# A change to a kernel

A Trainium2 kernel in raw Bass. Each change is traced through the code before it is run; then its result is given, and at the end why.

## The inputs

From the reference program:

~~~python
kernel_name = 'mk_xattn_ffn_d1_seqx_r8_d8fa98'
~~~

The reference program's inputs, by name, type and shape:

~~~text
x: float32 [32, 64, 512]
ctx_4096: float32 [32, 64, 512]
L0_xattn_Wq: float32 [512, 512]
L0_xattn_bq: float32 [512]
L0_xattn_Wk: float32 [512, 512]
L0_xattn_bk: float32 [512]
L0_xattn_Wv: float32 [512, 512]
L0_xattn_bv: float32 [512]
L0_xattn_interference: float32 [16, 4, 4]
L0_xattn_amp: float32 [1]
L0_xattn_Wo: float32 [512, 512]
L0_xattn_bo: float32 [512]
L0_ffn_qweight_gu: uint32 [64, 2752]
L0_ffn_qzeros_gu: uint32 [4, 344]
L0_ffn_scales_gu: float32 [4, 2752]
L0_ffn_g_idx_gu: int32 [512]
L0_ffn_qweight_down: uint32 [172, 512]
L0_ffn_qzeros_down: uint32 [10, 64]
L0_ffn_scales_down: float32 [10, 512]
L0_ffn_g_idx_down: int32 [1376]
~~~

## The kernel

This version passes the check below. Parts that the changes do not touch are left out, as marked.

~~~python
from contextlib import ExitStack
import concourse.bass as bass
from concourse import mybir
P = 128
F32 = mybir.dt.float32
F16 = mybir.dt.float16
BF16 = mybir.dt.bfloat16
I32 = mybir.dt.int32
U32 = mybir.dt.uint32
ALU = mybir.AluOpType
ACT = mybir.ActivationFunctionType
AX_X = mybir.AxisListType.X
ABSMAX = bass.bass_isa.ReduceOp.absmax
BATCH, SEQ, DM = 32, 64, 512
HEADS, SUP, DK = 16, 4, 8
INTER, GROUPS_GU, GROUPS_D = 1376, 4, 10
EPS = 1e-5
KB = DM // P
TOK = 256
TILES = TOK // P
NCHUNK = BATCH * SEQ // TOK
NB = TOK // SEQ
SLOTS = NB * HEADS // 4
FB = (INTER + P - 1) // P
UNITS = (FB + 1) // 2
VROW = 2 * 2 * DK + 1
LN_SCALE = 64.0
P_SCALE = 4096.0
TOP = 14
PASSES = ((0, 0), (0, 1), (1, 0))
OT_STEP = 10
T_ORDER = (["x2T0", "x2T1", "xT0", "xT1"] + [f"pT{s}" for s in range(OT_STEP)] + ["oT0"]
           + [f"pT{s}" for s in range(OT_STEP, SLOTS)] + ["oT1", "cT0", "cT1"])
T_USES = len(T_ORDER)
STEPS = SLOTS + 2
SLICES = 2 * STEPS
WORDER = (1, 2, 0, 3)
GU_COLS = [(h * INTER + c0, n) for h in range(2) for c0, n in ((0, 512), (512, 512), (1024, INTER - 1024))]
PIECES = [[(kb, False, c0, n) for c0, n in GU_COLS] for kb in range(KB)]
PIECES += [[(fb, True, 0, DM) for fb in range(f0, min(f0 + 4, FB))] for f0 in range(0, FB, 4)]
DQ_UNITS = [(i, unit) for i, piece in enumerate(PIECES) for unit in piece]
ND = len(DQ_UNITS)
PARTS = 3
def width(block):
    return min(P, INTER - P * block)
def reached(engine, semaphore, value):
    if isinstance(value, int) and value <= 0:
        return
    engine.wait_ge(semaphore, value)
def build(nc, x, ctx_in, Wq, bq, Wk, bk, Wv, bv, interference, amp, Wo, bo,
          qw_gu, qz_gu, sc_gu, gi_gu, qw_d, qz_d, sc_d, gi_d, out):
    with ExitStack() as stack:
        def sb(name, shape, dt):
            return stack.enter_context(nc.sbuf_tensor(name, shape, dt))
        def sem(name):
            return stack.enter_context(nc.semaphore(name))
        WT = sb("WT", [P, 4, 2, KB, DM], F16)
        WGU = sb("WGU", [P, 2, KB, 2 * INTER], F16)
        WD = sb("WD", [P, 2, FB, DM], F16)
# ... lines 60 to 62 left out
        bo_row = sb("bo_row", [P, DM], F32)
# ... lines 64 to 76 left out
        def carve(nbytes, dt, start=None):
            a = at[0] if start is None else start
            if start is None:
                at[0] += nbytes
            assert a % 4 == 0 and nbytes % 4 == 0 and a + nbytes <= arena_bytes, (a, nbytes)
            v = arena[:, a // 4:(a + nbytes) // 4]
            return v if dt == F32 else v.bitcast(dt)
        xin = carve(4096, F32).rearrange("p (t n) -> p t n", t=TILES)
# ... lines 85 to 93 left out
        vv_words = carve(NB * 2 * HEADS * VROW * 2, F32)
# ... lines 95 to 101 left out
        def carver(start):
            pos = [start]
            def take(nbytes, dt):
                pos[0] += nbytes
                return carve(nbytes, dt, pos[0] - nbytes)
            return take, pos
        take, pos = carver(setup_at)
        wraw = take(32768, F32).rearrange("p (w g n) -> p w g n", w=4, g=KB)
# ... lines 110 to 117 left out
        PIECE = 2 * INTER * 4
# ... lines 119 to 124 left out
        sc3_d = take(DM * 2, BF16)
# ... lines 126 to 128 left out
        def words(base, start, n):
            assert start + n <= base.shape[1]
            return base[:, start:start + n]
        sc3_gu = words(WD_f, 0, INTER).bitcast(BF16)
# ... lines 133 to 135 left out
        def temp(n):
            o[0] += n
            return words(WGU_f, o[0] - n, n)
        rest_gu, rest_d, scd = temp(2 * INTER), temp(DM), temp(DM)
# ... lines 140 to 144 left out
        bank = [stack.enter_context(nc.psum_tensor(f"bank{i}", [P, 512], F32)) for i in range(8)]
        SB, TB, JB, GB, UB = bank[0:2], bank[2:4], bank[4:6], bank[6], bank[7]
        MX = small[:, 0:10]
        MR = small[:, 10:20]
        BD = small[:, 20:31]
        PW = small[:, 31:42]
        SC = small[:, 42:53]
        IV = small[:, 53:64]
        KQ, KK, KV, KSM, KWO, KTANH, KH, KY = (small[:, 64 + i:65 + i] for i in range(8))
        T1, T2, T3, T4 = (small[:, 72 + i:73 + i] for i in range(4))
        MASK = small[:, 76:80]
        AMP = small[:, 80:81]
        GID = small[:, 81:82]
        NHALF = small[:, 82:83]
        BQR = small[:, 84:92]
        MXC = small[:, 92:92 + NCHUNK]
        GM = small[:, 100:101]
        S = {n: sem(n) for n in (
            *(f"w_loaded{w}" for w in range(4)), *(f"ctxm_loaded{c}" for c in range(NCHUNK)),
            "wo_permuted", "const_loaded", "sc_zeroed", "sc_loaded", "qw_loaded0", "qw_loaded1", "gi_loaded",
            "pool_const", "pool_iv", "pool_setup", "dve_setup", "t_ready", "fold_done", "fold_evicted", "bias_done", "bias_evicted",
            "max_ready", "max_all", "scale_ready", "whi_done", "wlo_done", "cmax_done", "gm_ready", "ident16_ready",
            "sc_high", "sc_rest", "hot_ready", "z_ready",
            "d_int", "d_conv", "d_gathered", "d_scaled", "d_w", "d_hi", "d_lo",
            "x_loaded", "ctx_loaded", "v_stacked", "y_stored0", "y_stored1",
            "tr_done", "proj_done", "s_done", "pv_done", "wo_done", "g_done", "u_done", "d_done",
            "t_hi", "qk_evicted", "v_hi", "exp_done", "tanh_done", "h_hi",
# ... lines 172 to 176 left out
        def ap(base, part, nparts, off, dims):
            a = base[part:part + nparts]
            return bass.AP(a.tensor, a.offset + off, [list(a.ap[0])] + [list(d) for d in dims])
        def t_at(c, name):
            if name.startswith("cT") and isinstance(c, int) and c < 0:
                return int(name[2:]) + 1
            if isinstance(c, int) and c == NCHUNK:
                return t_at(c - 1, f"cT{name[-1]}")
            return c * T_USES + T_ORDER.index(name) + 1
        def v_dmas(e, c):
            e.wait_ge(S["v_lo"], 2 * c + 2)
            row = HEADS * VROW
            for bb in range(2):
                for q in range(2):
                    e.dma_start(ap(vv, 64 * q, 64, (2 * bb + q) * row, [(4 * row, 2), (1, row)]),
                                ap(vsb, 64 * bb, 64, q * row, [(2 * row, 2), (1, row)])).then_inc(S["v_stacked"], 16)
        def sync_chunk(e, c, first=False, last=False):
            reached(e, S["pv_done"], SLOTS * c)
            v_dmas(e, c)
            if not last:
                e.wait_ge(S["tr_done"], t_at(c - 1, "cT1"))
                e.dma_start(cin, c_d[c + 1]).then_inc(S["ctx_loaded"], 16)
            if not first:
                store(e, c - 1)
            else:
                for i in range(2, len(PIECES)):
                    e.wait_ge(S["d_int"], units_before(i - 1))
                    load_piece(e, i)
            if not last:
                e.wait_ge(S["x2_ready"], 2 * c + 2)
                e.dma_start(xin, x_d[c + 1]).then_inc(S["x_loaded"], 16)
        def store(e, f):
            for t in range(TILES):
                e.wait_ge(S["y_ready"], 2 * f + t + 1)
                e.dma_start(y_d[f, :, t, :], x2[:, t, :]).then_inc(S[f"y_stored{t}"], 16)
        def sync_setup(e):
            for w in WORDER:
                e.dma_start(wraw[:, w], (Wq, Wk, Wv, Wo)[w].rearrange("(g p) n -> p g n", p=P)).then_inc(S[f"w_loaded{w}"], 16)
            e.dma_start(inter_all, interference.rearrange("h i j -> (h i j)").partition_broadcast(P)).then_inc(S["const_loaded"], 16)
            e.dma_start(AMP, amp.partition_broadcast(P)).then_inc(S["const_loaded"], 16)
            for i, b in enumerate((bq, bk)):
                e.dma_start(BQR[:, 4 * i:4 * i + 4], b.rearrange("(g p) -> p g", p=P), allow_slow_non_contiguous=True).then_inc(S["const_loaded"], 16)
            e.dma_start(bo_row[:, :], bo.partition_broadcast(P)).then_inc(S["const_loaded"], 16)
            e.dma_start(bv_row[:, 0:KB], bv.rearrange("(g p) -> p g", p=P), allow_slow_non_contiguous=True).then_inc(S["const_loaded"], 16)
            e.wait_ge(S["sc_zeroed"], 1)
            for i in range(PARTS):
                e.dma_start(scgu[32 * i:32 * i + GROUPS_GU, :], sc_gu).then_inc(S["sc_loaded"], 16)
                e.dma_start(scd[32 * i:32 * i + GROUPS_D, :], sc_d).then_inc(S["sc_loaded"], 16)
            e.dma_start(zraw_gu[0:GROUPS_GU, :], qz_gu).then_inc(S["gi_loaded"], 16)
            e.dma_start(zraw_d[0:GROUPS_D, :], qz_d).then_inc(S["gi_loaded"], 16)
            e.dma_start(gidx_gu[0:96, :].bitcast(I32), gi_gu.partition_broadcast(96)).then_inc(S["gi_loaded"], 16)
            e.dma_start(gidx_d[0:96, :].bitcast(I32), gi_d.partition_broadcast(96)).then_inc(S["gi_loaded"], 16)
            for c in range(NCHUNK):
                e.dma_start(cmax_st[:, c].rearrange("p (t n) -> p t n", t=TILES), c_d[c]).then_inc(S[f"ctxm_loaded{c}"], 16)
            e.dma_start(cin, c_d[0]).then_inc(S["ctx_loaded"], 16)
            e.dma_start(xin, x_d[0]).then_inc(S["x_loaded"], 16)
            load_piece(e, 0)
            load_piece(e, 1)
        piece_loads = lambda i: 1 if i < KB else len(PIECES[i])
        def load_piece(e, i):
            dst = qw_st[i % 2]
            if i < KB:
                e.dma_start(dst[:, 0:2 * INTER],
                            bass.AP(qw_gu.tensor, qw_gu.offset + i * 16 * 2 * INTER, [[2 * INTER, 16], [0, 8], [1, 2 * INTER]])
                            ).then_inc(S[f"qw_loaded{i % 2}"], 16)
                return
            for k, (fb, _, _, _) in enumerate(PIECES[i]):
                m = width(fb)
                e.dma_start(dst[0:m, k * DM:(k + 1) * DM],
                            bass.AP(qw_d.tensor, qw_d.offset + fb * 16 * DM, [[DM, m // 8], [0, 8], [1, DM]])
                            ).then_inc(S[f"qw_loaded{i % 2}"], 16)
        def units_before(i):
            return sum(len(piece) for piece in PIECES[:i])
        def pe_setup(e):
# ... lines 251 to 260 left out
            for i, w in enumerate(WORDER):
                banks = bank[4 * (i % 2):4 * (i % 2) + 4]
                e.wait_ge(S[f"w_loaded{w}"], 16)
                reached(e, S["fold_evicted"], i - 1)
                if i == 1:
                    e.wait_ge(S["bias_evicted"], 1)
                if w == 3:
                    e.wait_ge(S["wo_permuted"], 1)
                for cb in range(KB):
                    for g in range(KB):
# ... lines 271 to 276 left out
        def pe_dequant(e, n):
# ... lines 278 to 283 left out
            if n == 0:
                e.wait_ge(S["hot_ready"], 2)
                e.wait_ge(S["z_ready"], 2)
                e.wait_ge(S["sc_high"], 6)
                e.wait_ge(S["ident16_ready"], 1)
            reached(e, S["d_w"], n)
# ... lines 290 to 293 left out
        def t_free(e, c, name):
            n = t_at(c, name)
            reached(e, S["t_hi"], n - 2)
            reached(e, S["t_lo"], n - 2)
            return TB[(T_ORDER.index(name)) % 2]
        def pe_transpose_tiles(e, c, kind, src, ready, count):
            for t in range(TILES):
                name = f"{kind}{t}"
                tb = t_free(e, c, name)
                e.wait_ge(ready, count(t))
                for kb in range(KB):
                    mm = e.transpose(tb[:, kb * P:(kb + 1) * P], src[:, t, kb * P:(kb + 1) * P], ident[:, :])
                mm.then_inc(S["tr_done"], 1)
        def pe_project(e, w, G, jb):
            for g2 in range(2):
                g = 2 * G + g2
                n = 0
                for kb in range(KB):
                    for sp, mp in PASSES:
                        mm = e.matmul(jb[:, g2 * TOK:(g2 + 1) * TOK], WT[:, w, sp, kb, g * P:(g + 1) * P],
                                      actT[:, mp, kb, :], start=(n == 0), stop=(n == 11))
                        n += 1
            mm.then_inc(S["proj_done"], 1)
        def pe_rows(e, w, t, jb, done):
            n = 0
            for kb in range(KB):
                for sp, mp in PASSES:
                    mm = e.matmul(jb[:, :], actT[:, sp, kb, t * P:(t + 1) * P], WT[:, w, mp, kb, :],
                                  start=(n == 0), stop=(n == 11))
                    n += 1
            mm.then_inc(done, 1)
# ... lines 325 to 356 left out
        def pe_chunk(e, c, first=False, last=False):
            f = None if first else c - 1
            if first:
                e.wait_ge(S["fold_evicted"], 4)
                pe_transpose_tiles(e, -1, "cT", cin, S["ctx_loaded"], lambda t: 16)
                e.wait_ge(S["wlo_done"], 1)
            e.wait_ge(S["t_lo"], t_at(c - 1, "cT1"))
            reached(e, S["x2_part"], 2 * c - 1)
            pe_project(e, 1, 0, JB[0])
            reached(e, S["x2_part"], 2 * c)
            pe_project(e, 1, 1, JB[1])
            if not first:
                pe_transpose_tiles(e, c, "x2T", xln, S["x2ln_ready"], lambda t: 2 * (c - 1) + t + 1)
            for t in range(TILES):
                e.wait_ge(S["qk_evicted"], 4 * c + t + 1)
                pe_rows(e, 2, t, JB[t], S["proj_done"])
            pe_transpose_tiles(e, c, "xT", xln, S["xln_ready"], lambda t: 2 * c + t + 1)
            e.wait_ge(S["t_lo"], t_at(c, "xT1"))
            for G in range(2):
                e.wait_ge(S["v_evicted"], 2 * c + G + 1)
# ... lines 377 to 380 left out
            def ffn_slice():
                due[0] += 1
                if first:
                    pe_dequant(e, due[0] - 2)
                    return
                while spent[0] < total * due[0] / SLICES:
                    cost = next(ffn, None)
                    if cost is None:
                        break
                    spent[0] += cost
# ... lines 391 to 440 left out
        def pe_o_transpose(e, c, pair):
            tb = t_free(e, c, f"oT{pair}")
            e.wait_ge(S["o_ready"], SLOTS * c + 8 * pair + 8)
            for b2 in range(2):
                for hh in range(2):
                    k = 2 * b2 + hh
                    mm = e.transpose(tb[:, k * P:(k + 1) * P], obuf[:, b2, hh * P:(hh + 1) * P], ident[:, :])
            mm.then_inc(S["tr_done"], 1)
        def halves(name):
# ... lines 450 to 461 left out
            return (tb[:, :].rearrange("p (k t) -> p k t", k=KB),
                    [dst[:, i, :, t * P:(t + 1) * P] for i in range(2)], scale)
        def act_hi(e, c, name):
            e.wait_ge(S["tr_done"], t_at(c, name))
            src, dst, scale = halves(name)
            if name.startswith("oT"):
                for b2 in range(2):
                    ins = e.activation(dst[b2][0], src[b2], ACT.Copy)
            else:
                ins = e.activation(dst[0], src, ACT.Copy, scale=scale)
            ins.then_inc(S["t_hi"], 1)
        def dve_lo(e, c, name):
            e.wait_ge(S["t_hi"], t_at(c, name))
            src, dst, scale = halves(name)
            if name.startswith("oT"):
                for b2 in range(2):
                    ins = e.scalar_tensor_tensor(dst[b2][1], src[b2], scale, dst[b2][0], ALU.mult, ALU.subtract)
            else:
                ins = e.scalar_tensor_tensor(dst[1], src, scale, dst[0], ALU.mult, ALU.subtract)
            ins.then_inc(S["t_lo"], 1)
        def ffn_slots():
            total = 12 * 2 * FB + 2 * 2 * 3 * FB
            g, u, spent = [], [], 0
            for n in range(UNITS):
                k = 12 * min(2, FB - 2 * n)
                g.append(spent + k)
                u.append(spent + 2 * k)
                spent += 2 * k
            d = [spent + 6 * FB, spent + 12 * FB]
            where = lambda x: -(-x * SLICES // total) - 1
            return [where(v) for v in g], [where(v) for v in u], [where(v) for v in d]
        G_AT, U_AT, D_AT = ffn_slots()
        def act_setup(e):
            e.wait_ge(S["sc_loaded"], 32 * PARTS)
            def scale_part(i):
                if i > 0:
                    e.wait_ge(S["sc_rest"], 2 * i)
                for k, (dst, src) in enumerate(((sc3_gu, scgu if i == 0 else rest_gu), (sc3_d, scd if i == 0 else rest_d))):
                    e.activation(dst[0:96 - 32 * i, :], src[0:96 - 32 * i, :], ACT.Copy).then_inc(S["sc_high"], 1)
            scale_part(0)
            e.wait_ge(S["bias_done"], 1)
            e.activation(bv_row[:, :], bank[5][:, :], ACT.Copy)
            e.activation(bqk[:, :, :].rearrange("p a b -> p (a b)"), bank[4][:, 0:8], ACT.Copy).then_inc(S["bias_evicted"], 1)
            for i, w in enumerate(WORDER):
                e.wait_ge(S["fold_done"], i + 1)
                for cb in range(KB):
                    ins = e.activation(wraw[:, w, cb], bank[4 * (i % 2) + cb][:, :], ACT.Copy)
                ins.then_inc(S["fold_evicted"], 1)
            scale_part(1)
            e.wait_ge(S["scale_ready"], 1)
            for w in WORDER:
                e.activation(WT[:, w, 0], wraw[:, w], ACT.Copy, scale=SC[:, w:w + 1]).then_inc(S["whi_done"], 1)
            scale_part(2)
        def act_dequant_hi(e, n):
            if not 0 <= n < ND:
                return
            _, (blk, down, c0, cols) = DQ_UNITS[n]
            m = width(blk) if down else P
            dst = WD[0:m, 0, blk, :] if down else WGU[:, 0, blk, c0:c0 + cols]
            e.wait_ge(S["d_w"], n + 1)
            e.activation(dst, dq[n % 4][0:m, 0:cols], ACT.Copy).then_inc(S["d_hi"], 1)
        def act_dequant_scaled(e, n):
            if not 0 <= n < ND:
                return
            _, (blk, down, c0, cols) = DQ_UNITS[n]
            m = width(blk) if down else P
            e.wait_ge(S["d_gathered"], n + 1)
            reached(e, S["d_lo"], n - 3)
            e.activation(dq[n % 4][0:m, 0:cols], GB[0:m, 0:cols], ACT.Copy,
                         scale=SC[0:m, 6:7] if down else SC[0:m, 5:6]).then_inc(S["d_scaled"], 1)
        def act_dequant(e, k):
            act_dequant_scaled(e, k - 1)
            act_dequant_hi(e, k - 2)
            act_dequant_conv(e, k)
        def act_dequant_conv(e, n):
            if not 0 <= n < ND:
                return
            _, (blk, down, c0, cols) = DQ_UNITS[n]
            m = width(blk) if down else P
            e.wait_ge(S["d_int"], n + 1)
            reached(e, S["d_gathered"], n - 1)
            e.activation(wbf[n % 2][0:m, 0:cols], wint[n % 2][0:m, 0:cols], ACT.Copy).then_inc(S["d_conv"], 1)
        def act_qk(e, c, i, w, G):
            e.wait_ge(S["proj_done"], 6 * c + i + 1)
            if w == 1:
                if not (isinstance(c, int) and c == 0):
                    e.wait_ge(S["tr_done"], t_at(c - 1, f"pT{SLOTS - 2 + G}"))
            else:
                e.wait_ge(S["v_lo"], 2 * c + G + 1)
            for g2 in range(2):
                g = 2 * G + g2
                ins = e.activation(pring[:, G, g2 * TOK:(g2 + 1) * TOK], JB[G][:, g2 * TOK:(g2 + 1) * TOK], ACT.Identity,
                                   bias=bqk[:, w, g:g + 1], scale=(KQ if w == 0 else KK))
            ins.then_inc(S["qk_evicted"], 1)
# ... lines 556 to 565 left out
                if U_AT[u] + 1 == slot:
                    e.wait_ge(S["h_ready"], UNITS * f + u + 1)
                    e.activation(hT[0:m, 0, 2 * u:2 * u + blocks, :].rearrange("p a t -> p (a t)"),
                                 hbuf[0:m, u % 2, 0:cols], ACT.Copy).then_inc(S["h_hi"], 1)
        def act_chunk(e, c, first=False, last=False):
            f = None if first else c - 1
            if first:
                act_hi(e, -1, "cT0"), act_hi(e, -1, "cT1")
            act_qk(e, c, 0, 1, 0)
            act_qk(e, c, 1, 1, 1)
            if not first:
                act_hi(e, c, "x2T0"), act_hi(e, c, "x2T1")
            for t in range(TILES):
                e.wait_ge(S["v_evicted"], 2 * c + t + 1)
                reached(e, S["v_stacked"], 64 * c)
                e.activation(ap(vsb[:, t], 0, P, 0, [(VROW, HEADS), (HEADS * VROW, 2), (1, 16)]),
                             pring[:, t, :].rearrange("p (h q n) -> p h q n", h=HEADS, q=2), ACT.Copy).then_inc(S["v_hi"], 1)
            act_hi(e, c, "xT0"), act_hi(e, c, "xT1")
            act_qk(e, c, 4, 0, 0)
            act_qk(e, c, 5, 0, 1)
            for step in range(STEPS + 1):
                if not first:
                    act_ffn(e, f, 2 * step - 1)
                else:
                    act_dequant(e, 2 * step - 1)
                if step == OT_STEP + 1:
                    act_hi(e, c, "oT0")
                if 1 <= step <= SLOTS:
                    s = step - 1
                    reached(e, S["pv_done"], SLOTS * c + s - 1)
                    act_hi(e, c, f"pT{s}")
                if not first:
                    act_ffn(e, f, 2 * step)
                else:
                    act_dequant(e, 2 * step)
                if step < SLOTS:
                    e.wait_ge(S["sub_done"], SLOTS * c + step + 1)
                    e.activation(pring[:, step % 2, :], pring[:, step % 2, :], ACT.Exp, scale=KSM).then_inc(S["exp_done"], 1)
            act_hi(e, c, "oT1")
            if not last:
                e.wait_ge(S["wo_done"], 2 * c + 2)
                act_hi(e, c, "cT0"), act_hi(e, c, "cT1")
        n_setup = [0]
        def link(e, ins):
            n_setup[0] += 1
            ins.then_inc(S["dve_setup"], 1)
            e.wait_ge(S["dve_setup"], n_setup[0])
        def dve_setup(e):
# ... lines 614 to 623 left out
            for k in range(2):
                for v in range(2):
                    e.tensor_scalar(MASK[:, 2 * k + v:2 * k + v + 1], smalli[:, 2 + k:3 + k], float(v), None, ALU.is_equal)
            link(e, e.tensor_copy(T1, smalli[:, 4:5]))
            e.tensor_scalar(eye4, eye4, T1, None, ALU.is_equal)
            link(e, e.tensor_tensor(T3, smalli[:, 6:7], T1, ALU.add))
            link(e, e.tensor_scalar(own, own, T3, None, ALU.is_equal))
            e.wait_ge(S["const_loaded"], 16 * 6)
            link(e, e.tensor_tensor(inter_own.rearrange("p (g j n) -> p g j n", g=KB, j=SUP),
                                    ap(inter_all, 0, P, 0, [(64, KB), (1, SUP), (SUP, 16)]),
                                    ap(own, 0, P, 0, [(0, KB), (0, SUP), (1, 16)]), ALU.mult))
            link(e, e.tensor_reduce(iv, inter_own.rearrange("p (n k) -> p n k", k=16), AX_X, ALU.add))
            link(e, e.tensor_scalar(T2, AMP, 0.1, None, ALU.mult))
            for g in range(KB):
                link(e, e.scalar_tensor_tensor(iv[:, 4 * g:4 * g + 4], iv[:, 4 * g:4 * g + 4], T2, eye4, ALU.mult, ALU.add))
            e.wait_ge(S["pool_const"], 2)
            for g in range(KB):
# ... lines 641 to 649 left out
            for g in range(KB):
                for hh in range(2):
                    for j in range(2):
                        ins = e.tensor_copy(wop[g][:, (2 * hh + j) * P:(2 * hh + j + 1) * P].rearrange("p (h q d) -> p h q d", h=8, q=2),
                                            ap(wraw[:, 3, g], 0, P, 256 * hh + j, [(32, 8), (2, 2), (4, 8)]))
            ins.then_inc(S["wo_permuted"], 1)
            e.wait_ge(S["gi_loaded"], 64)
            for i, (groups, cols, raw, dst) in enumerate(((GROUPS_GU, 2 * INTER, zraw_gu, z_gu), (GROUPS_D, DM, zraw_d, z_d))):
                reached(e, S["z_ready"], i)
# ... lines 659 to 662 left out
                e.tensor_scalar(dst[0:groups, 0:cols], zint[0:groups, 0:cols], -1.0, -1.0, ALU.mult, ALU.add).then_inc(S["z_ready"], 1)
            e.wait_ge(S["sc_loaded"], 32 * PARTS)
            e.tensor_reduce(MX[0:GROUPS_GU, 8:9], scgu[0:GROUPS_GU, :], AX_X, ALU.max, apply_absolute_value=True)
            e.tensor_reduce(MX[0:GROUPS_D, 9:10], scd[0:GROUPS_D, :], AX_X, ALU.max, apply_absolute_value=True)
# ... lines 667 to 670 left out
            for i, w in enumerate(WORDER):
                e.wait_ge(S["fold_evicted"], i + 1)
                e.tensor_reduce(MX[:, w:w + 1], wraw[:, w], mybir.AxisListType.XY, ALU.max, apply_absolute_value=True)
            for c in range(NCHUNK):
                e.wait_ge(S[f"ctxm_loaded{c}"], 16)
                ins = e.tensor_reduce(MXC[:, c:c + 1], cmax_st[:, c], AX_X, ALU.max, apply_absolute_value=True)
            link(e, ins)
            e.tensor_reduce(MX[:, 4:5], MXC, AX_X, ALU.max).then_inc(S["max_ready"], 1)
            e.wait_ge(S["max_all"], 1)
            link(e, e.tensor_copy(BD[:, 0:5], MR[:, 0:5]))
            link(e, e.tensor_scalar(BD[:, 5:7], MR[:, 8:10], 16.0, None, ALU.mult))
            link(e, e.scalar_tensor_tensor(BD[:, 7:8], MR[:, 0:1], float(DM), MR[:, 5:6], ALU.mult, ALU.add))
            link(e, e.tensor_scalar(T1, MR[:, 4:5], float(DM), None, ALU.mult))
            link(e, e.scalar_tensor_tensor(BD[:, 8:9], MR[:, 1:2], T1, MR[:, 6:7], ALU.mult, ALU.add))
            link(e, e.scalar_tensor_tensor(BD[:, 9:10], MR[:, 2:3], T1, MR[:, 7:8], ALU.mult, ALU.add))
            link(e, e.tensor_scalar(T2, BD[:, 5:6], float(DM), None, ALU.mult))
            link(e, e.tensor_tensor(BD[:, 10:11], T2, T2, ALU.mult))
            link(e, e.tensor_scalar(BD, BD, 1e-30, None, ALU.max))
# ... lines 689 to 691 left out
            def product(dst, terms, factor):
                link(e, e.tensor_scalar(dst, terms[0], factor, None, ALU.mult))
                for t in terms[1:]:
                    link(e, e.tensor_scalar(dst, dst, t, None, ALU.mult))
# ... lines 696 to 704 left out
            product(KY, [inv(10), inv(6)], 1.0)
            link(e, e.tensor_scalar(bqk[:, 0, :], bqk[:, 0, :], sc(7), None, ALU.mult))
            link(e, e.tensor_scalar(bqk[:, 1, :], bqk[:, 1, :], sc(8), None, ALU.mult))
            e.tensor_scalar(bv_row[:, :], bv_row[:, :], sc(9), None, ALU.mult).then_inc(S["scale_ready"], 1)
            for i, w in enumerate(WORDER):
                e.wait_ge(S["whi_done"], i + 1)
                e.scalar_tensor_tensor(WT[:, w, 1], wraw[:, w], sc(w), WT[:, w, 0], ALU.mult, ALU.subtract).then_inc(S["wlo_done"], 1)
            e.wait_ge(S["wlo_done"], 4)
            link(e, e.memset(vv_words, 0.0))
            e.memset(vsb[:, 0, :, :, VROW - 1:VROW], 1.0)
            link(e, e.memset(vsb[:, 1, :, :, VROW - 1:VROW], 1.0))
        def dve_dequant_int(e, n):
            if not 0 <= n < ND:
                return
            i, (blk, down, c0, cols) = DQ_UNITS[n]
            m = width(blk) if down else P
            if n == units_before(i):
                earlier = sum(piece_loads(k) for k in range(i % 2, i + 1, 2))
                e.wait_ge(S[f"qw_loaded{i % 2}"], 16 * earlier)
            reached(e, S["d_conv"], n - 1)
            at_col = (blk % 4) * DM if down else c0
            e.tensor_scalar(wint[n % 2][0:m, 0:cols], qw_st[i % 2][0:m, at_col:at_col + cols],
                            smalli[0:m, 1:2].bitcast(U32), 15,
                            ALU.logical_shift_right, ALU.bitwise_and).then_inc(S["d_int"], 1)
        def dve_dequant_w(e, n):
            if not 0 <= n < ND:
                return
            _, (blk, down, c0, cols) = DQ_UNITS[n]
            m = width(blk) if down else P
            w = dq[n % 4][0:m, 0:cols]
            e.wait_ge(S["d_scaled"], n + 1)
            e.tensor_tensor(w, w, UB[0:m, 0:cols], ALU.mult).then_inc(S["d_w"], 1)
        def ln_stats(e, c, k, src):
            e.bn_stats(stats[:, k, :], src).then_inc(S["ln_step"], 1)
            e.wait_ge(S["ln_step"], 8 * c + 2 * k + 1)
            e.memset(T4, 0.0)
            e.bn_aggr(mv[:, k, :], stats[:, k, :]).then_inc(S["ln_step"], 1)
            e.wait_ge(S["ln_step"], 8 * c + 2 * k + 2)
            e.tensor_scalar(vareps[:, k:k + 1], mv[:, k, 1:2], EPS, LN_SCALE ** -2, ALU.add, ALU.mult).then_inc(S["ln_var"], 1)
        def ln_apply(e, c, k, src, done):
            e.wait_ge(S["ln_rstd"], 4 * c + k + 1)
            e.tensor_scalar(xln[:, k % 2, :], src, mv[:, k, 0:1], rstd[:, k:k + 1], ALU.subtract, ALU.mult).then_inc(done, 1)
        def dve_mask(e, c, n, w, G):
            e.wait_ge(S["qk_evicted"], 4 * c + n + 1)
            if n == 0:
                reached(e, S["s_done"], SLOTS * c)
            dst = (qm, km)[w][:, :, 8 * G:8 * G + 8]
            src = pring[:, G, :].rearrange("p (n t) -> p n t", n=8)
            for v in range(2):
                mk = MASK[:, 2 * w + v:2 * w + v + 1]
                ins = e.tensor_scalar(dst[:, 0, :, v, :], src, mk, None, ALU.mult)
            ins.then_inc(S["m_hi"], 1)
            e.wait_ge(S["m_hi"], 4 * c + n + 1)
            for v in range(2):
                mk = MASK[:, 2 * w + v:2 * w + v + 1]
                ins = e.scalar_tensor_tensor(dst[:, 1, :, v, :], src, mk, dst[:, 0, :, v, :], ALU.mult, ALU.subtract)
            ins.then_inc(S["qm_ready"], 1)
# ... lines 762 to 777 left out
        def dve_ffn(e, f, slot):
            for u in range(UNITS):
# ... lines 780 to 785 left out
                if U_AT[u] == slot:
                    e.wait_ge(S["u_done"], UNITS * f + u + 1)
                    e.wait_ge(S["g_freed"], UNITS * f + u + 1)
                    e.scalar_tensor_tensor(hb, hb, KH[0:m], UB[0:m, 0:cols], ALU.mult, ALU.mult).then_inc(S["h_ready"], 1)
            for t in range(TILES):
                if D_AT[t] == slot:
                    e.wait_ge(S["d_done"], 2 * f + t + 1)
                    e.scalar_tensor_tensor(x2[:, t, :], (GB, UB)[t][:, :], KY, x2[:, t, :], ALU.mult, ALU.add).then_inc(S["y_ready"], 1)
        def dve_chunk(e, c, first=False, last=False):
            f = None if first else c - 1
            if first:
                dve_lo(e, -1, "cT0"), dve_lo(e, -1, "cT1")
            e.wait_ge(S["x_loaded"], 16 * (c + 1))
            for t in range(TILES):
                ln_stats(e, c, t, xin[:, t, :])
            dve_mask(e, c, 0, 1, 0)
            dve_mask(e, c, 1, 1, 1)
            if not first:
                dve_lo(e, c, "x2T0"), dve_lo(e, c, "x2T1")
            for t in range(TILES):
                e.wait_ge(S["proj_done"], 6 * c + 3 + t)
                e.scalar_tensor_tensor(pring[:, t, :], JB[t][:, :], KV, bv_row[:, :], ALU.mult, ALU.add).then_inc(S["v_evicted"], 1)
                e.wait_ge(S["v_hi"], 2 * c + t + 1)
                e.tensor_tensor(ap(vsb[:, t], 0, P, 16, [(VROW, HEADS), (HEADS * VROW, 2), (1, 16)]),
                                pring[:, t, :].rearrange("p (h q n) -> p h q n", h=HEADS, q=2),
                                ap(vsb[:, t], 0, P, 0, [(VROW, HEADS), (HEADS * VROW, 2), (1, 16)]), ALU.subtract).then_inc(S["v_lo"], 1)
            for t in range(TILES):
                if not first:
# ... lines 814 to 818 left out
            for step in range(STEPS + 1):
# ... lines 820 to 841 left out
                else:
                    dve_dequant_int(e, 2 * step), dve_dequant_w(e, 2 * step - 1)
            dve_lo(e, c, "oT1")
            for t in range(TILES):
                e.wait_ge(S["wo_done"], 2 * c + t + 1)
                if not first:
                    e.wait_ge(S[f"y_stored{t}"], 16 * (f + 1))
                e.scalar_tensor_tensor(x2[:, t, :], JB[t][:, :], KWO, xin[:, t, :], ALU.mult, ALU.add).then_inc(S["x2_part"], 1)
                e.wait_ge(S["x2_part"], 2 * c + t + 1)
                e.tensor_tensor(x2[:, t, :], x2[:, t, :], bo_row[:, :], ALU.add).then_inc(S["x2_ready"], 1)
                e.wait_ge(S["x2_ready"], 2 * c + t + 1)
                ln_stats(e, c, 2 + t, x2[:, t, :])
            for t in range(TILES):
                ln_apply(e, c, 2 + t, x2[:, t, :], S["x2ln_ready"])
            if not last:
                dve_lo(e, c, "cT0"), dve_lo(e, c, "cT1")
        def pool_link(e, ins):
            n_pool[0] += 1
            ins.then_inc(S["pool_setup"], 1)
            e.wait_ge(S["pool_setup"], n_pool[0])
        n_pool = [0]
        def pool_setup(e):
            e.iota(smalli[:, 0:1], [[0, 1]], base=0, channel_multiplier=1)
            e.iota(own, [[1, 16]], base=0, channel_multiplier=0, allow_small_or_imprecise_dtypes=True)
            e.iota(eye4, [[1, 4]], base=0, channel_multiplier=0, allow_small_or_imprecise_dtypes=True).then_inc(S["pool_iv"], 1)
            e.memset(ident[:, :], 0.0)
            pool_link(e, e.memset(maskm, 1.0))
            e.affine_select(out=ident[:, :], in_=ident[:, :], compare_op=ALU.not_equal, fill=1.0, base=0,
                            pattern=[[-1, P]], channel_multiplier=1).then_inc(S["pool_const"], 1)
            v = maskm.rearrange("p (a m d) -> p a m d", a=4, m=4)
            pat = [[-32, 4], [0, 4], [-4, 8]]
            pool_link(e, e.affine_select(out=v, in_=v, compare_op=ALU.is_ge, fill=0.0, base=0, pattern=pat,
                                         channel_multiplier=1))
            e.affine_select(out=v, in_=v, compare_op=ALU.is_ge, fill=0.0, base=3, pattern=[[32, 4], [0, 4], [4, 8]],
                            channel_multiplier=-1).then_inc(S["pool_const"], 1)
            e.memset(scd[0:96, :], 0.0)
            e.memset(scgu[0:96, :], 0.0).then_inc(S["sc_zeroed"], 1)
            e.wait_ge(S["sc_high"], 2)
            e.tensor_tensor(rest_gu[0:96, :], scgu[0:96, :], sc3_gu[0:96, :], ALU.subtract).then_inc(S["sc_rest"], 1)
            e.tensor_tensor(rest_d[0:96, :], scd[0:96, :], sc3_d[0:96, :], ALU.subtract).then_inc(S["sc_rest"], 1)
            e.wait_ge(S["gi_loaded"], 64)
            e.wait_ge(S["gm_ready"], 1)
            for groups, rows, gidx, hot in ((GROUPS_GU, DM, gidx_gu, hot_gu), (GROUPS_D, INTER, gidx_d, hot_d)):
                h, g = hot_f[0:96, 0:rows], gidx[0:96, :]
                pool_link(e, e.tensor_copy(h, g.bitcast(I32)))
                pool_link(e, e.tensor_scalar(g, h, 0.0, float(groups), ALU.is_lt, ALU.mult))
                pool_link(e, e.tensor_tensor(h, h, g, ALU.add))
                pool_link(e, e.tensor_scalar(h, h, 0.0, float(groups - 1), ALU.max, ALU.min))
                pool_link(e, e.tensor_scalar(hot[0:96, :], h, GM[0:96], None, ALU.is_equal))
            ins = e.memset(small[:, 101:102], 0.0).then_inc(S["hot_ready"], 2)
            e.wait_ge(S["max_ready"], 1)
            e.partition_all_reduce(MR, MX, P, ABSMAX).then_inc(S["max_all"], 1)
            e.wait_ge(S["sc_rest"], 2)
            e.wait_ge(S["sc_high"], 4)
            e.tensor_tensor(rest_gu[0:64, :], rest_gu[0:64, :], sc3_gu[0:64, :], ALU.subtract).then_inc(S["sc_rest"], 1)
            e.tensor_tensor(rest_d[0:64, :], rest_d[0:64, :], sc3_d[0:64, :], ALU.subtract).then_inc(S["sc_rest"], 1)
        def pool_dequant_lo(e):
            for n, (_, (blk, down, c0, cols)) in enumerate(DQ_UNITS):
                m = width(blk) if down else P
                hi, lo = ((WD[0:m, i, blk, :] if down else WGU[:, i, blk, c0:c0 + cols]) for i in range(2))
                e.wait_ge(S["d_hi"], n + 1)
                e.tensor_tensor(lo, dq[n % 4][0:m, 0:cols], hi, ALU.subtract).then_inc(S["d_lo"], 1)
        def pool_ln(e, c, ks):
            for k in ks:
                e.wait_ge(S["ln_var"], 4 * c + k + 1)
                e.tensor_tensor(rstd[:, k:k + 1], vareps[:, k:k + 1], NHALF, ALU.pow).then_inc(S["ln_rstd"], 1)
        def pool_ffn(e, f):
            for u in range(UNITS):
                blocks = min(2, FB - 2 * u)
                m, cols = width(2 * u), blocks * TOK
                flat = lambda i: hT[0:m, i, 2 * u:2 * u + blocks, :].rearrange("p a t -> p (a t)")
                e.wait_ge(S["h_hi"], UNITS * f + u + 1)
                e.tensor_tensor(flat(1), hbuf[0:m, u % 2, 0:cols], flat(0), ALU.subtract).then_inc(S["h_lo"], 1)
        block = stack.enter_context(nc.Block())
        @block.sync
        def _(sp):
            sync_setup(sp)
            sync_chunk(sp, 0, first=True)
            with sp.Fori(1, NCHUNK - 1) as c:
                sync_chunk(sp, c)
            sync_chunk(sp, NCHUNK - 1, last=True)
            store(sp, NCHUNK - 1)
            for t in range(TILES):
                sp.wait_ge(S[f"y_stored{t}"], 16 * NCHUNK)
        @block.tensor
        def _(pe):
            pe_setup(pe)
            pe_chunk(pe, 0, first=True)
            pe.wait_ge(S["d_lo"], ND)
            with pe.Fori(1, NCHUNK - 1) as c:
                pe_chunk(pe, c)
            pe_chunk(pe, NCHUNK - 1, last=True)
            pe_transpose_tiles(pe, NCHUNK, "x2T", xln, S["x2ln_ready"], lambda t: 2 * (NCHUNK - 1) + t + 1)
            pe.wait_ge(S["t_lo"], t_at(NCHUNK, "x2T1"))
            for _ in pe_ffn(pe, NCHUNK - 1):
                pass
        @block.scalar
        def _(act):
            act_setup(act)
            act_chunk(act, 0, first=True)
            act.wait_ge(S["d_lo"], ND)
            with act.Fori(1, NCHUNK - 1) as c:
                act_chunk(act, c)
            act_chunk(act, NCHUNK - 1, last=True)
            act_hi(act, NCHUNK, "x2T0"), act_hi(act, NCHUNK, "x2T1")
            for slot in range(SLICES + 1):
                act_ffn(act, NCHUNK - 1, slot)
        @block.vector
        def _(dve):
            dve_setup(dve)
            dve_chunk(dve, 0, first=True)
            with dve.Fori(1, NCHUNK - 1) as c:
                dve_chunk(dve, c)
            dve_chunk(dve, NCHUNK - 1, last=True)
            dve_lo(dve, NCHUNK, "x2T0"), dve_lo(dve, NCHUNK, "x2T1")
            for slot in range(SLICES + 1):
                dve_ffn(dve, NCHUNK - 1, slot)
        @block.gpsimd
        def _(pool):
            pool_setup(pool)
            pool_ln(pool, 0, (0, 1))
            pool_dequant_lo(pool)
            pool_ln(pool, 0, (2, 3))
            with pool.Fori(1, NCHUNK) as c:
                pool_ln(pool, c, (0, 1))
                pool_ffn(pool, c - 1)
                pool_ln(pool, c, (2, 3))
            pool_ffn(pool, NCHUNK - 1)
_INS = ["x", "ctx_4096", "L0_xattn_Wq", "L0_xattn_bq", "L0_xattn_Wk", "L0_xattn_bk", "L0_xattn_Wv", "L0_xattn_bv",
        "L0_xattn_interference", "L0_xattn_amp", "L0_xattn_Wo", "L0_xattn_bo", "L0_ffn_qweight_gu", "L0_ffn_qzeros_gu",
        "L0_ffn_scales_gu", "L0_ffn_g_idx_gu", "L0_ffn_qweight_down", "L0_ffn_qzeros_down", "L0_ffn_scales_down",
        "L0_ffn_g_idx_down"]
def kernel(**inputs):
# ... lines 975 to 979 left out
    for name in _INS:
        a = np.ascontiguousarray(inputs[name])
        arrays[f"in_{name}"] = a
        args.append(nc.dram_tensor(f"in_{name}", a.shape, mybir.dt.from_np(a.dtype), kind="ExternalInput").ap())
    out = nc.dram_tensor("out_y", (BATCH, SEQ, DM), F32, kind="ExternalOutput").ap()
# ... lines 985 to 988 left out
~~~

## The check

Each version is built for the chip and then run in the instruction-level simulator with its race detector on. The run must end, and the outputs must be finite and agree with the reference within bounds. A version can fail by a data race, a semaphore race, a deadlock, NaN or inf, wrong values, a read of memory that it has not written, or a refusal by the build. The simulator fills memory that was never written with NaN and refuses most reads of bytes that still belong to an earlier tile.

## Change 1, to the kernel above

~~~diff
--- before.py
+++ after.py
@@ -161,7 +161,7 @@
         GM = small[:, 100:101]
         S = {n: sem(n) for n in (
             *(f"w_loaded{w}" for w in range(4)), *(f"ctxm_loaded{c}" for c in range(NCHUNK)),
-            "wo_permuted", "const_loaded", "sc_zeroed", "sc_loaded", "qw_loaded0", "qw_loaded1", "gi_loaded",
+            "wo_permuted", "const_loaded", "bo_loaded", "vv_zeroed", "sc_zeroed", "sc_loaded", "qw_loaded0", "qw_loaded1", "gi_loaded",
             "pool_const", "pool_iv", "pool_setup", "dve_setup", "t_ready", "fold_done", "fold_evicted", "bias_done", "bias_evicted",
             "max_ready", "max_all", "scale_ready", "whi_done", "wlo_done", "cmax_done", "gm_ready", "ident16_ready",
             "sc_high", "sc_rest", "hot_ready", "z_ready",
@@ -183,8 +183,10 @@
             if isinstance(c, int) and c == NCHUNK:
                 return t_at(c - 1, f"cT{name[-1]}")
             return c * T_USES + T_ORDER.index(name) + 1
-        def v_dmas(e, c):
+        def v_dmas(e, c, first):
             e.wait_ge(S["v_lo"], 2 * c + 2)
+            if first:
+                e.wait_ge(S["vv_zeroed"], 1)
             row = HEADS * VROW
             for bb in range(2):
                 for q in range(2):
@@ -192,7 +194,7 @@
                                 ap(vsb, 64 * bb, 64, q * row, [(2 * row, 2), (1, row)])).then_inc(S["v_stacked"], 16)
         def sync_chunk(e, c, first=False, last=False):
             reached(e, S["pv_done"], SLOTS * c)
-            v_dmas(e, c)
+            v_dmas(e, c, first)
             if not last:
                 e.wait_ge(S["tr_done"], t_at(c - 1, "cT1"))
                 e.dma_start(cin, c_d[c + 1]).then_inc(S["ctx_loaded"], 16)
@@ -210,14 +212,13 @@
                 e.wait_ge(S["y_ready"], 2 * f + t + 1)
                 e.dma_start(y_d[f, :, t, :], x2[:, t, :]).then_inc(S[f"y_stored{t}"], 16)
         def sync_setup(e):
-            for w in WORDER:
-                e.dma_start(wraw[:, w], (Wq, Wk, Wv, Wo)[w].rearrange("(g p) n -> p g n", p=P)).then_inc(S[f"w_loaded{w}"], 16)
             e.dma_start(inter_all, interference.rearrange("h i j -> (h i j)").partition_broadcast(P)).then_inc(S["const_loaded"], 16)
             e.dma_start(AMP, amp.partition_broadcast(P)).then_inc(S["const_loaded"], 16)
             for i, b in enumerate((bq, bk)):
                 e.dma_start(BQR[:, 4 * i:4 * i + 4], b.rearrange("(g p) -> p g", p=P), allow_slow_non_contiguous=True).then_inc(S["const_loaded"], 16)
-            e.dma_start(bo_row[:, :], bo.partition_broadcast(P)).then_inc(S["const_loaded"], 16)
             e.dma_start(bv_row[:, 0:KB], bv.rearrange("(g p) -> p g", p=P), allow_slow_non_contiguous=True).then_inc(S["const_loaded"], 16)
+            for w in WORDER:
+                e.dma_start(wraw[:, w], (Wq, Wk, Wv, Wo)[w].rearrange("(g p) n -> p g n", p=P)).then_inc(S[f"w_loaded{w}"], 16)
             e.wait_ge(S["sc_zeroed"], 1)
             for i in range(PARTS):
                 e.dma_start(scgu[32 * i:32 * i + GROUPS_GU, :], sc_gu).then_inc(S["sc_loaded"], 16)
@@ -232,6 +233,7 @@
             e.dma_start(xin, x_d[0]).then_inc(S["x_loaded"], 16)
             load_piece(e, 0)
             load_piece(e, 1)
+            e.dma_start(bo_row[:, :], bo.partition_broadcast(P)).then_inc(S["bo_loaded"], 16)
         piece_loads = lambda i: 1 if i < KB else len(PIECES[i])
         def load_piece(e, i):
             dst = qw_st[i % 2]
@@ -498,7 +500,6 @@
                     e.wait_ge(S["sc_rest"], 2 * i)
                 for k, (dst, src) in enumerate(((sc3_gu, scgu if i == 0 else rest_gu), (sc3_d, scd if i == 0 else rest_d))):
                     e.activation(dst[0:96 - 32 * i, :], src[0:96 - 32 * i, :], ACT.Copy).then_inc(S["sc_high"], 1)
-            scale_part(0)
             e.wait_ge(S["bias_done"], 1)
             e.activation(bv_row[:, :], bank[5][:, :], ACT.Copy)
             e.activation(bqk[:, :, :].rearrange("p a b -> p (a b)"), bank[4][:, 0:8], ACT.Copy).then_inc(S["bias_evicted"], 1)
@@ -507,10 +508,14 @@
                 for cb in range(KB):
                     ins = e.activation(wraw[:, w, cb], bank[4 * (i % 2) + cb][:, :], ACT.Copy)
                 ins.then_inc(S["fold_evicted"], 1)
+                if i == 1:
+                    scale_part(0)
             scale_part(1)
             e.wait_ge(S["scale_ready"], 1)
-            for w in WORDER:
+            for i, w in enumerate(WORDER):
                 e.activation(WT[:, w, 0], wraw[:, w], ACT.Copy, scale=SC[:, w:w + 1]).then_inc(S["whi_done"], 1)
+                if i == 0:
+                    act_hi(e, -1, "cT0"), act_hi(e, -1, "cT1")
             scale_part(2)
         def act_dequant_hi(e, n):
             if not 0 <= n < ND:
@@ -569,8 +574,6 @@
                                  hbuf[0:m, u % 2, 0:cols], ACT.Copy).then_inc(S["h_hi"], 1)
         def act_chunk(e, c, first=False, last=False):
             f = None if first else c - 1
-            if first:
-                act_hi(e, -1, "cT0"), act_hi(e, -1, "cT1")
             act_qk(e, c, 0, 1, 0)
             act_qk(e, c, 1, 1, 1)
             if not first:
@@ -628,7 +631,7 @@
             e.tensor_scalar(eye4, eye4, T1, None, ALU.is_equal)
             link(e, e.tensor_tensor(T3, smalli[:, 6:7], T1, ALU.add))
             link(e, e.tensor_scalar(own, own, T3, None, ALU.is_equal))
-            e.wait_ge(S["const_loaded"], 16 * 6)
+            e.wait_ge(S["const_loaded"], 16 * 5)
             link(e, e.tensor_tensor(inter_own.rearrange("p (g j n) -> p g j n", g=KB, j=SUP),
                                     ap(inter_all, 0, P, 0, [(64, KB), (1, SUP), (SUP, 16)]),
                                     ap(own, 0, P, 0, [(0, KB), (0, SUP), (1, 16)]), ALU.mult))
@@ -676,6 +679,9 @@
                 ins = e.tensor_reduce(MXC[:, c:c + 1], cmax_st[:, c], AX_X, ALU.max, apply_absolute_value=True)
             link(e, ins)
             e.tensor_reduce(MX[:, 4:5], MXC, AX_X, ALU.max).then_inc(S["max_ready"], 1)
+            e.wait_ge(S["x_loaded"], 16)
+            for t in range(TILES):
+                ln_stats(e, 0, t, xin[:, t, :])
             e.wait_ge(S["max_all"], 1)
             link(e, e.tensor_copy(BD[:, 0:5], MR[:, 0:5]))
             link(e, e.tensor_scalar(BD[:, 5:7], MR[:, 8:10], 16.0, None, ALU.mult))
@@ -709,8 +715,9 @@
             for i, w in enumerate(WORDER):
                 e.wait_ge(S["whi_done"], i + 1)
                 e.scalar_tensor_tensor(WT[:, w, 1], wraw[:, w], sc(w), WT[:, w, 0], ALU.mult, ALU.subtract).then_inc(S["wlo_done"], 1)
+                if i == 0:
+                    dve_lo(e, -1, "cT0"), dve_lo(e, -1, "cT1")
             e.wait_ge(S["wlo_done"], 4)
-            link(e, e.memset(vv_words, 0.0))
             e.memset(vsb[:, 0, :, :, VROW - 1:VROW], 1.0)
             link(e, e.memset(vsb[:, 1, :, :, VROW - 1:VROW], 1.0))
         def dve_dequant_int(e, n):
@@ -793,11 +800,10 @@
                     e.scalar_tensor_tensor(x2[:, t, :], (GB, UB)[t][:, :], KY, x2[:, t, :], ALU.mult, ALU.add).then_inc(S["y_ready"], 1)
         def dve_chunk(e, c, first=False, last=False):
             f = None if first else c - 1
-            if first:
-                dve_lo(e, -1, "cT0"), dve_lo(e, -1, "cT1")
-            e.wait_ge(S["x_loaded"], 16 * (c + 1))
-            for t in range(TILES):
-                ln_stats(e, c, t, xin[:, t, :])
+            if not first:
+                e.wait_ge(S["x_loaded"], 16 * (c + 1))
+                for t in range(TILES):
+                    ln_stats(e, c, t, xin[:, t, :])
             dve_mask(e, c, 0, 1, 0)
             dve_mask(e, c, 1, 1, 1)
             if not first:
@@ -848,6 +854,8 @@
                     e.wait_ge(S[f"y_stored{t}"], 16 * (f + 1))
                 e.scalar_tensor_tensor(x2[:, t, :], JB[t][:, :], KWO, xin[:, t, :], ALU.mult, ALU.add).then_inc(S["x2_part"], 1)
                 e.wait_ge(S["x2_part"], 2 * c + t + 1)
+                if first and t == 0:
+                    e.wait_ge(S["bo_loaded"], 16)
                 e.tensor_tensor(x2[:, t, :], x2[:, t, :], bo_row[:, :], ALU.add).then_inc(S["x2_ready"], 1)
                 e.wait_ge(S["x2_ready"], 2 * c + t + 1)
                 ln_stats(e, c, 2 + t, x2[:, t, :])
@@ -879,6 +887,13 @@
             e.wait_ge(S["sc_high"], 2)
             e.tensor_tensor(rest_gu[0:96, :], scgu[0:96, :], sc3_gu[0:96, :], ALU.subtract).then_inc(S["sc_rest"], 1)
             e.tensor_tensor(rest_d[0:96, :], scd[0:96, :], sc3_d[0:96, :], ALU.subtract).then_inc(S["sc_rest"], 1)
+            e.wait_ge(S["max_ready"], 1)
+            e.partition_all_reduce(MR, MX, P, ABSMAX).then_inc(S["max_all"], 1)
+            pool_ln(e, 0, (0, 1))
+            e.wait_ge(S["sc_rest"], 2)
+            e.wait_ge(S["sc_high"], 4)
+            e.tensor_tensor(rest_gu[0:64, :], rest_gu[0:64, :], sc3_gu[0:64, :], ALU.subtract).then_inc(S["sc_rest"], 1)
+            e.tensor_tensor(rest_d[0:64, :], rest_d[0:64, :], sc3_d[0:64, :], ALU.subtract).then_inc(S["sc_rest"], 1)
             e.wait_ge(S["gi_loaded"], 64)
             e.wait_ge(S["gm_ready"], 1)
             for groups, rows, gidx, hot in ((GROUPS_GU, DM, gidx_gu, hot_gu), (GROUPS_D, INTER, gidx_d, hot_d)):
@@ -889,12 +904,8 @@
                 pool_link(e, e.tensor_scalar(h, h, 0.0, float(groups - 1), ALU.max, ALU.min))
                 pool_link(e, e.tensor_scalar(hot[0:96, :], h, GM[0:96], None, ALU.is_equal))
             ins = e.memset(small[:, 101:102], 0.0).then_inc(S["hot_ready"], 2)
-            e.wait_ge(S["max_ready"], 1)
-            e.partition_all_reduce(MR, MX, P, ABSMAX).then_inc(S["max_all"], 1)
-            e.wait_ge(S["sc_rest"], 2)
-            e.wait_ge(S["sc_high"], 4)
-            e.tensor_tensor(rest_gu[0:64, :], rest_gu[0:64, :], sc3_gu[0:64, :], ALU.subtract).then_inc(S["sc_rest"], 1)
-            e.tensor_tensor(rest_d[0:64, :], rest_d[0:64, :], sc3_d[0:64, :], ALU.subtract).then_inc(S["sc_rest"], 1)
+            e.wait_ge(S["wlo_done"], 4)
+            e.memset(vv_words, 0.0).then_inc(S["vv_zeroed"], 1)
         def pool_dequant_lo(e):
             for n, (_, (blk, down, c0, cols)) in enumerate(DQ_UNITS):
                 m = width(blk) if down else P
@@ -959,7 +970,6 @@
         @block.gpsimd
         def _(pool):
             pool_setup(pool)
-            pool_ln(pool, 0, (0, 1))
             pool_dequant_lo(pool)
             pool_ln(pool, 0, (2, 3))
             with pool.Fori(1, NCHUNK) as c:
~~~

### Trace

1. The diff, hunk by hunk.
- Semaphores: `bo_loaded` and `vv_zeroed` are added.
- `v_dmas`/`sync_chunk`: a `first` flag; the first chunk's SP waits `vv_zeroed` >= 1 before writing `vv`.
- `sync_setup`: constants are loaded before `wraw`; the `bo_row` load goes last, on `bo_loaded`.
- `act_setup`: `scale_part(0)` moves behind the second fold eviction; `act_hi` of cT0 and cT1 (TB banks, `actT`, `t_hi`) moves between the first and second `WT` high parts.
- `dve_setup`: `const_loaded` limit 96 to 80; `ln_stats` for chunk 0 between `max_ready` and `max_all`; `dve_lo` of cT0 and cT1 (`t_lo`) after the first `WT` low part; the `vv_words` memset is removed.
- `dve_chunk`: chunk 0 no longer does `dve_lo` or `ln_stats`; a `bo_loaded` wait is added.
- `pool_setup`: the all-reduce, `pool_ln(0,(0,1))` and the second remainders move ahead of the one-hot work; the `vv_words` memset comes last, after `wlo_done` >= 4.

2. `const_loaded`. Remaining increments: `inter_all`, `AMP`, bq, bk, `bv_row`, which is 5 x 16 = 80. The DVE wait is `16 * 5`. All five must finish to reach 80. Part of `pe_setup` is left out, so any wait on this semaphore there is not visible.

3. `bo_row`. Its reader is `e.tensor_tensor(x2[:, t, :], x2[:, t, :], bo_row[:, :], ALU.add)`. In chunk 0, t=0, `e.wait_ge(S["bo_loaded"], 16)` stands directly before it. One DMA adds 16, so 16 means all data has landed. t=1 and later chunks follow on the same DVE stream, past that wait.

4. Can the new order deadlock? Pool: `sc_zeroed`, then `sc_high` >= 2, which comes from `scale_part(0)` after two folds; the folds need nothing from Pool past `sc_zeroed` as far as printed. Pool then waits `max_ready`: DVE needs `fold_evicted` 4 and the ctxm loads. ACT's `scale_part(0)` waits only `sc_loaded`, already passed, so the fold loop continues. `scale_part(1)` waits `sc_rest` 2, which Pool gives before its `max_ready` wait. `pool_ln(0,(0,1))` waits `ln_var` 1 and 2; DVE gives them after `max_ready` and before waiting `max_all`, needing only `x_loaded` 16 from SP. `max_all` precedes `pool_ln` on Pool. No cycle here.

5. Transposes of context. ACT, after its first `whi_done`, waits `tr_done` >= 1 and 2. PE's `pe_chunk` does `e.wait_ge(S["fold_evicted"], 4)`, then the cT transposes with `ctx_loaded` 16, and only then `e.wait_ge(S["wlo_done"], 1)`. So PE issues the transposes without waiting for ACT's high parts. DVE does w=1's low part, waits `t_hi` 1 and 2, and adds `t_lo` 1 and 2. No cycle either. Banks 2 and 3 were evicted by fold i=2, covered by `fold_evicted` 4.

6. What did the moved `dve_lo` order? Before, DVE did all four `WT[:, w, 1]` writes in `dve_setup`, waited `wlo_done` 4, and only in `dve_chunk` did `dve_lo(e, -1, "cT0"), dve_lo(e, -1, "cT1")`. Thus `t_lo` = 2 implied all four low weights. Now, with `WORDER = (1, 2, 0, 3)`, the loop is: i=0, write `WT[:, 1, 1]`, `wlo_done` 1, then `dve_lo` twice, `t_lo` 2. Then i=1 waits `whi_done` 2 and writes `WT[:, 2, 1]`. So `t_lo` = 2 now implies only `wlo_done` 1.

7. Which PE reads leaned on that? Chunk 0 of `pe_chunk`: `wlo_done` 1; `t_lo` >= t_at(-1,"cT1") = 2; `x2_part` -1 and 0, skipped by `reached`; `pe_project(e, 1, 0, JB[0])` and `pe_project(e, 1, 1, JB[1])`, which read w=1 only and are covered by `wlo_done` 1. Then t=0: `e.wait_ge(S["qk_evicted"], 4 * c + t + 1)` with value 1, and `pe_rows(e, 2, t, JB[t], S["proj_done"])`. `pe_rows` reads `WT[:, w, mp, kb, :]` over `PASSES = ((0, 0), (0, 1), (1, 0))`; the second pass has mp=1, so PE reads `WT[:, 2, 1, kb, :]`. Its writer is DVE's i=1 instruction, signalled by `wlo_done` 2.

8. Does `qk_evicted` 1 carry `wlo_done` 2 indirectly? It is raised by ACT in `act_qk(e, 0, 0, 1, 0)`, which waits `proj_done` 1 and, for w=1 and c=0, nothing else. Before it ACT ran all four `WT` high parts (waiting `scale_ready`, plus `tr_done` for the transposes) and `scale_part(2)`, which waits `sc_rest` 4. Pool raises `sc_rest` 3 and 4 after `max_all`, `ln_var` and `sc_high` 4, all before its new `wlo_done` 4 wait. No wait on DVE's low part for w=2 sits on that path. `proj_done` 1 comes from PE itself, which knows `wlo_done` 1 and `t_lo` 2. `pe_rows` has no waits of its own. The printed stretch of `pe_chunk` from the `fold_evicted` wait to these rows has no gap. So the DVE write of `WT[:, 2, 1]` and the PE read are unordered. For t=1 the wait is `qk_evicted` 2, from the same ACT stream, and is equally silent about it.

9. Would duration alone hide it? The two projections take 48 matmuls and ACT still has three high parts to do, so DVE's w=2 write may well end first in time. That is no ordering: the engines have separate instruction streams, synchronised only through semaphores, as the Trainium skill's architecture overview states, and it calls unsynced concurrent access to one memory a hazard. The race detector looks for just such a pair.

10. The other weights. w=0 is read for the q projection after `e.wait_ge(S["t_lo"], t_at(c, "xT1"))`; that `dve_lo` is in `dve_chunk`, after DVE's `e.wait_ge(S["wlo_done"], 4)`. w=3 comes later still. The gap is confined to w=2.

11. `vv_words`. Pool waits `wlo_done` 4, clears 4*2*16*33*2 = 8448 bytes per partition, and raises `vv_zeroed`; the first SP write waits it. The memset is on SBUF, legal for Pool. `gidx` and `hot_f` are now used after `max_all`; their addresses are partly in left-out lines, so overlap with early chunk buffers cannot be judged. The deletion on DVE left `vsb` memsets behind the same `wlo_done` 4 wait.

12. `ln_stats` early: `ln_step` values 1 to 4 for k=0,1 come in the same sequence as before, and k=2,3 continue at 5. `xin` is covered by the `x_loaded` 16 wait. Where `stats` and `mv` lie is left out.

13. Weighing: the waits for `bo_row`, `vv` and the Pool reorder hold in the printed lines. The one fault found is the lost ordering of `WT[:, 2, 1]`: written by DVE after `t_lo` 2, read by PE in chunk 0's value rows behind `wlo_done` 1, `t_lo` 2 and `qk_evicted`, none of which covers it. The access pair is missing an order on every schedule, whatever the timing. The forecast is a data race.

Verdict before the run: it fails with a data race (chance of passing: 7 in 100).

### Result

The version failed with a data race.

~~~text
RaceCondition: Single-core race (core 0)
READ(WT) without proper synchronization with prior op WRITE(WT) which is DVE instruction #130, but this READ is only synchronized with DVE instructions through #129.
Prior Instruction I-4825 : DVE TensorScalarPtr wait:S[whi_done]>=2 out=[dt.float16@WT_set+10240:[[16384, 128], [1, 2048]]] in=[dt.float32@arena_set+8192:[[26368, 128], [1, 2048]], dt.float32@small_set+44:[[104, 128], [1, 1]], dt.float16@WT_set+8192:[[16384, 128], [1, 2048]]] op0=AluOpType.mult reverse0=False op1=AluOpType.subtract reverse1=False apply_transpose=False is_tensor_scalar_addr=False is_scalar_tensor_tensor=True is_tensor_tensor_scan=False negate_second_output=False  update:S[wlo_done]++1
Current Instruction I-333 :  PE Matmult out=[dt.float32@bank4_set:[[512, 128], [1, 512]]] in=[dt.float16@WT_set+10240:[[16384, 128], [1, 512]], dt.float16@arena_set+4096:[[52736, 128], [1, 128]]] start_tensor_calc=False stop_tensor_calc=False tile_size=(128, 128) tile_position=(0, 0) 
~~~

## Trying a fix

Steps 6 to 8 found it: DVE #130, I-4825, writes `WT[:, 2, 1]`; PE I-333 is ordered only through #129. ACT should wait `wlo_done` 4 before `act_qk`: `qk_evicted` then carries it.

~~~diff
--- before.py
+++ after.py
@@ -575,4 +575,6 @@
         def act_chunk(e, c, first=False, last=False):
             f = None if first else c - 1
+            if first:
+                e.wait_ge(S["wlo_done"], 4)
             act_qk(e, c, 0, 1, 0)
             act_qk(e, c, 1, 1, 1)
~~~

PE's value rows wait for `qk_evicted` 1, which ACT now raises only after all four low parts. The key projection may still start at `wlo_done` 1. No cycle arises: ACT has already given every `whi_done` and both `t_hi` counts that DVE needs. The remaining risk is left-out placement: Pool's one-hot buffers now stay in use after `max_all` and may overlap chunk 0 buffers. That could be a second, hidden race, but passing is likelier. Chance of passing: 72 in 100.

The patched version passed the check.

The run confirms that the reported race is gone; the patched version was not run on a chip. The patch cures the fault but adds more order than the message asks: `wlo_done` 2 covers `WT[:, 2, 1]`. Waiting for 4 gives up the overlap of the key evictions with DVE's last low parts. A `wlo_done` 2 wait on PE before `pe_rows` would order the reported pair too.

## Why change 1 failed

The deciding rule, that engines run independently and only semaphores order them, is the Trainium skill's architecture overview; the message applies it. In the passing kernel `e.wait_ge(S["wlo_done"], 4)` stood on DVE ahead of the first `dve_lo` calls, so PE's wait on `t_lo` protected the value rows. On a chip nothing orders the pair either, so stale weights are possible, though 48 matmuls may hide it (not run).

The trace in hindsight. The forecast was right, and steps 6 to 8 decided it. Step 1 is too wide on `dve_chunk`: chunk 0 there loses the first `dve_lo` pair and `ln_stats` for k=0,1, and still runs `ln_stats` for k=2,3 and later `dve_lo` calls. Recounted: `t_at(-1, "cT1")` is 2; the two projections issue 2·2·12 = 48 matmuls; `vv_words` is 4·2·16·33·2 = 8448 bytes per partition. Steps 2, 11 and 12 marked left-out lines (waits in `pe_setup`, arena addresses, places of `stats` and `mv`). The patched version adds only a `wlo_done` 4 wait on ACT. Its pass settles those doubts, and the order in steps 4 and 5, for the simulator and with that wait in place only.

To carry over. When a signalling step moves ahead of part of a loop it used to follow, list every wait on its semaphore and recount which earlier reads and writes that value still covers: here `t_lo` 2 fell from four low weight parts to one.
